# A change to a kernel

A Trainium2 kernel in Tile. Each change is traced through the code before it is run; then its result is given, and at the end why.

## The reference

~~~python
import numpy as np
import jax
import jax.numpy as jnp
def _softmax(x, axis=-1):
    return jax.nn.softmax(x, axis=axis)
def _gelu(x):
    return jax.nn.gelu(x, approximate=True)
def _silu(x):
    return jax.nn.silu(x)
def _sigmoid(x):
    return jax.nn.sigmoid(x)
def _layernorm(x, axis=-1, eps=1e-05):
    m = jnp.mean(x, axis=axis, keepdims=True)
    v = jnp.var(x, axis=axis, keepdims=True)
    return (x - m) / jnp.sqrt(v + eps)
def _scatter_add(tgt, idx, src, axis=0):
    return tgt.at[idx].add(src)
def _segment_sum(src, seg, n):
    return jax.ops.segment_sum(src, seg, n)
kernel_name = 'mk_cond_resid_d1_seqx_r2_324d77'
def setup_inputs(seed: int=0):
    np.random.seed(seed)
    _w = jnp.asarray
    def _rec_inputs():
        import jax
        import jax.numpy as jnp
        _rk = jax.random.key(seed)
        x = 7.22e-05 + 1 * jax.random.normal(jax.random.fold_in(_rk, 1), (16, 512, 1024), jnp.float32)
        _lenS = 512 - jax.random.randint(jax.random.fold_in(_rk, 7), (16,), 0, max(1, 512 // 4) + 1, jnp.int32)
        _lenS2 = 512 - jax.random.randint(jax.random.fold_in(_rk, 8), (16,), 0, max(1, 512 // 4) + 1, jnp.int32)
        cond_2048 = jax.random.bernoulli(jax.random.fold_in(_rk, 11), 0.5063, (16, 1024)).astype(jnp.float32)
        return (x, cond_2048)
    x, cond_2048 = _rec_inputs()
    def _L0_cond_setup():
        import jax, jax.numpy as jnp
        import numpy as np
        NH = 8
        NEG = -1e+30
        key = jax.random.key(seed)
        k1, k2, k3, k4 = jax.random.split(key, 4)
        B, D, T = (4, 512, 1024)
        x = jax.random.normal(k1, (B, D, T), dtype=jnp.float32)
        mask = jax.random.randint(k2, (B, T), 0, 2).astype(jnp.float32)
        lim = float(np.sqrt(6.0 / (D + D)))
        Wq = jax.random.uniform(k3, (D, D), dtype=jnp.float32, minval=-lim, maxval=lim)
        Wo = jax.random.uniform(k4, (D, D), dtype=jnp.float32, minval=-lim, maxval=lim)
        return {'x': x, 'mask': mask, 'Wq': Wq, 'Wo': Wo}
    _L0_cond_all = _L0_cond_setup()
    _L0_cond_in = {k: v for k, v in _L0_cond_all.items() if k in ('Wq', 'Wo')}
    del _L0_cond_all
    return {'x': x, 'cond_2048': cond_2048, 'L0_cond_Wq': _L0_cond_in['Wq'], 'L0_cond_Wo': _L0_cond_in['Wo']}
def reference(x, cond_2048, L0_cond_Wq, L0_cond_Wo):
    import jax
    import jax.numpy as jnp
    def _L0_cond_ref(x, mask, Wq, Wo):
        import jax, jax.numpy as jnp
        import numpy as np
        NH = 8
        NEG = -1e+30
        B, D, T = x.shape
        dk = D // NH
        scale = 1.0 / jnp.sqrt(jnp.asarray(dk, x.dtype))
        xt = jnp.transpose(x, (0, 2, 1))
        q = xt @ Wq.T
        qh = q.reshape(B, T, NH, dk).transpose(0, 2, 1, 3)
        scores = scale * jnp.einsum('bhqd,bhkd->bhqk', qh, qh)
        cmask = mask[:, None, None, :]
        rmask = mask[:, None, :, None]
        logits = (scores * cmask + (1.0 - cmask) * NEG) * rmask
        attn = jax.nn.softmax(logits, axis=-1)
        ctx = jnp.einsum('bhqk,bhkd->bhqd', attn, qh)
        ctx = ctx.transpose(0, 2, 1, 3).reshape(B, T, D)
        out = ctx @ Wo.T
        return jnp.transpose(out, (0, 2, 1))
    x = x + _L0_cond_ref(x, cond_2048, L0_cond_Wq, L0_cond_Wo)
    return x
_drawn_inputs = setup_inputs
def setup_inputs(seed=0):
    import zlib
    import numpy as np
    out = dict(_drawn_inputs(seed))
    spreads = {}
    factors = {}
    for name, (base, spread) in spreads.items():
        noise = np.random.default_rng([zlib.crc32(name.encode()), seed]).standard_normal(out[name].shape)
        drawn = base * np.exp(spread * noise) if base else spread * noise
        out[name] = jnp.asarray(drawn.astype(out[name].dtype))
    for name, factor in factors.items():
        out[name] = (out[name] * factor).astype(out[name].dtype)
    return out
~~~

## The kernel

This version passes the check below. Parts that the changes do not touch are left out, as marked.

~~~python
from contextlib import ExitStack, contextmanager
import numpy as np
import concourse.bacc as bacc
import concourse.bass as bass
import concourse.tile as tile
from concourse import mybir
from concourse.bass_utils import run_bass_kernel_spmd
from concourse.masks import make_identity
F32 = mybir.dt.float32
F32R = mybir.dt.float32r
F16 = mybir.dt.float16
I32 = mybir.dt.int32
AF = mybir.ActivationFunctionType
ALU = mybir.AluOpType
AX = mybir.AxisListType
PS = bass.MemoryType.PSUM
P = 128
D = 512
T = 1024
H = 8
DK = 64
NP = H // 2
DC = D // P
TB = T // P
SCALE = 0.125
NEG = -1.0e30
C = 544
CT = C - 512
CX = 560
HG = H // 2
NB = TB + 1
NMIN = 384
MMAX = 18.0
LIFT = 15 * float(np.log(2.0))
MMIN = 2.0 ** -13
SX = 256.0
SW = 4096.0
XMAX = 32768.0
WMAX = 16384.0
HPO = 300
RATES = {"T": 1.0, "D": 0.65, "A": 0.3, "X": 0.3}
MOST = {"T": 2.0, "D": 1.3, "A": 1.1, "X": 1.0}
APART = 2.4
PB = 6
class Fast:
    def __init__(self, ctx, tc, x, x_nat, mask_t, wq_t, wo_t, out):
# ... lines 47 to 50 left out
        pool = lambda name, bufs, **k: ctx.enter_context(tc.tile_pool(name=name, bufs=bufs, **k))
# ... lines 52 to 56 left out
        self.S = self.ps_s.tile([P, 4 * 512], F32, tag="s", name="pss")
# ... lines 58 to 68 left out
    def sb(self, shape, dt, tag, bufs=1):
        return self.one.tile(shape, dt, tag=tag, bufs=bufs, name=tag)
    def pm(self, shape):
        return self.ps_m.tile(shape, F32, tag="m", name="pm")
    def then(self, i):
        if self.last_pe is not None:
            self.tc.add_manual_dep(i.ins, self.last_pe.name,
                                   mybir.DependencyInfo(mybir.DependencyClass.NoSync, mybir.DependencyReason.DATA),
                                   reason="products keep the order of the text")
        self.last_pe = self.pe = i.ins
        return i
    def mm(self, out, lhsT, rhs, start=True, stop=True):
        return self.then(self.nc.tensor.matmul(out, lhsT=lhsT, rhs=rhs, start=start, stop=stop))
    def tr(self, out, x, ident):
        return self.then(self.nc.tensor.transpose(out, x, ident))
    def setup(self, mask_t):
        nc, const = self.nc, self.const
        B = self.B
        fixed = self.fixed = lambda name, shape, dt=F32: const.tile(shape, dt, name=name)
# ... lines 88 to 95 left out
        def iota(name, shape, pattern, base=0, mult=0, dt=F32):
            t = fixed(name, shape, dt)
            nc.gpsimd.iota(t, pattern=pattern, base=base, channel_multiplier=mult,
                           allow_small_or_imprecise_dtypes=True)
            return t
# ... lines 101 to 157 left out
    def load(self, name, c, half=None, after=None):
        if name not in self.w:
            self.w[name] = tuple(self.fixed("w" + name + k, [P, DC, D], F16) for k in "hl")
        cols = slice(0, D) if half is None else slice(half * D // 2, (half + 1) * D // 2)
        raw = self.sb([P, D], F32, "xa", 16)[:, cols]
        self.once(self.nc.sync.dma_start(out=raw, in_=self.src[name][c * P:(c + 1) * P, cols]), after)
        self.raw[name, c, half] = raw, cols
    def split(self, name, c, half=None):
        self.drip(("s", name), 0.65, lambda: self.split_now(name, c, half), "A")
    def split_now(self, name, c, half):
        nc = self.nc
        raw, cols = self.raw[name, c, half]
        hi, lo = (w[:, c, cols] for w in self.w[name])
        with self.behind(*self.exp):
            nc.scalar.activation(hi, raw, AF.Copy, scale=SW)
        nc.vector.scalar_tensor_tensor(lo, raw, SW, hi, ALU.mult, ALU.subtract)
# ... lines 174 to 195 left out
    def sort(self, b0, b1):
        nc, B = self.nc, self.B - 2
        n, bs = b1 - b0, slice(b0 - 2, b1 - 2)
        mh = self.sb([P, 4, TB], F16, "mhs")[:, :n]
        each = self.sb([P, n, TB, B], F16, "tmp", 2)
        nc.vector.tensor_tensor(each, self.at16[:, bs].unsqueeze(2).broadcast_to([P, n, TB, B]),
                                self.later16.rearrange("p b j -> p j b").unsqueeze(1).broadcast_to([P, n, TB, B]), ALU.mult)
        with nc.allow_low_precision(reason="one of the terms is 0 or 1, the others are 0"):
            nc.vector.tensor_reduce(mh, each, AX.X, ALU.add)
        return mh
    def active(self, b0, b1):
        nc = self.nc
        if b0:
            mh = self.sort(b0, b1)
            self.act = mh, mh
            return
        B = b1 - b0
        mb = self.sb([P, B, TB], F32, "sc", 3)
        nc.vector.tensor_scalar(mb, self.mt[:, b0:b1], 0.5, None, ALU.is_gt)
        mh = self.sb([P, B, TB], F16, "mh")
        nc.vector.tensor_copy(mh, mb)
        self.act = mb, mh
    def slots(self, b0, b1):
        nc = self.nc
        B = b1 - b0
        NC = B * TB
# ... lines 222 to 265 left out
    def facts(self, b0, b1):
        self.facts_sums(b0, b1)
        self.facts_end(b0, b1)
    def facts_sums(self, b0, b1):
        nc = self.nc
        B = b1 - b0
# ... lines 272 to 286 left out
    def facts_end(self, b0, b1):
        nc = self.nc
        B = b1 - b0
        ok = self.ok[:, b0:b1]
        t = self.sb([P, B], F32, "sc", 3)
        pe = self.pm([P, B])
        self.mm(pe, lhsT=self.on16, rhs=self.whole_masks, start=True, stop=True)
        with self.hurry():
            nc.vector.tensor_scalar(t, pe, float(T), None, ALU.is_equal)
        nc.vector.tensor_tensor(ok, ok, t, ALU.mult)
    def hot(self, b):
        nc = self.nc
        self.drip(("h", b), 1.2, lambda: self.hot_now(b))
    def hot_now(self, b):
        nc = self.nc
        ol = self.st[b]["ol"] = self.sb([P, TB, P], F16, "tmp", 2)
        lo = self.lo[:, b]
        self.once(nc.vector.tensor_tensor(ol, self.io128.unsqueeze(1).broadcast_to([P, TB, P]),
                                          lo.unsqueeze(2).broadcast_to([P, TB, P]), ALU.is_equal),
                  self.beat if b > 1 else None)
    def index(self, b):
# ... lines 308 to 317 left out
        with self.behind(i):
            A = s["A"] = self.wide[b]
# ... lines 320 to 331 left out
    def behind(self, *ins):
        with ExitStack() as st:
            for i in ins:
                st.enter_context(self.tc.issue_after(i))
            yield
    def once(self, dma, after):
        if after is not None:
            self.tc.add_manual_dep(dma.ins, after.name,
                                   mybir.DependencyInfo(mybir.DependencyClass.Sync, mybir.DependencyReason.DATA),
                                   reason="other transfers come first")
    def warm(self, n):
        t = self.pm([P, P])
        for _ in range(n):
            self.mm(t, lhsT=self.on16, rhs=self.on16)
    def post(self, transfer, before=None, urgent=True, due=lambda: 0.0):
        if self.paced:
            (self.urgent if urgent else self.spare).append([before, transfer, due])
        else:
            if before:
                before()
            transfer()
    def drip(self, key, cost, f, line="D", wait=0.0):
        if self.paced:
            self.lines[line].append((key, cost, f, self.now + wait))
        else:
            f()
    def pop(self, name, k=0):
        x = self.lines[name].pop(k)
        self.credit[name] -= x[1]
        x[2]()
    def need(self, key):
        for name, line in self.lines.items():
            while True:
                k = next((k for k, x in enumerate(line) if x[0] == key), None)
                if k is None:
                    break
                self.pop(name, k)
    def after(self, t):
        self.idle += t
        self.now += t
        for _ in range(self.pair):
            self.issue()
        for name, line in self.lines.items():
            self.credit[name] = min(self.credit[name] + self.rates[name] * t, MOST[name])
            while True:
                k = next((k for k, x in enumerate(line) if x[3] <= self.now), None)
                if k is None or line[k][1] > self.credit[name]:
                    break
                self.pop(name, k)
# ... lines 381 to 394 left out
    def rows(self, idx, tile):
        n = idx.shape[0]
        with self.behind(*self.pool):
            dma = self.nc.gpsimd.indirect_dma_start(out=tile[:n], out_offset=None, in_=self.x,
                                                    in_offset=bass.IndirectOffsetOnAxis(ap=idx, axis=0))
        self.once(dma, self.beat)
        self.pool = [dma.ins]
        return tile
    def gather(self, b, j):
        self.post(lambda: self.gather_now(b, j))
    def gather_now(self, b, j):
        s = self.st[b]
        if j < 4:
            s["xa"].append(self.rows(s["idx"][:, j:j + 1], self.sb([P, D], F32, "xa", 16)))
        else:
            s["xt"] = self.rows(s["idx"][:s["A"] - 512, 4:5], self.sb([P, D], F32, "xt"))
    def start(self, b):
        s = self.st[b] = {"xa": [], "hl": [], "v": [], "c": [], "xm": [], "ps": {}, "parts": [], "blocks": []}
        s["ms2"] = self.sb([P, 2 * DC], F32, "ms2", 2)
    def load_half(self, b, k, after=None):
        c, h = k // 2, k % 2
        t = self.sb([P, T // 2], F32, *((("xm", 2), ("ub", 2), ("xi", 4), ("xi", 4))[k // 2 if b < 2 else 0]))
        self.once(self.nc.sync.dma_start(out=t, in_=self.x_nat[b, c * P:(c + 1) * P, h * T // 2:(h + 1) * T // 2]), after)
        self.st[b]["xm"].append(t)
    def sum_half(self, b, k):
        self.drip(("m", b), 1.0, lambda: self.sum_now(b, k), "A")
    def sum_now(self, b, k):
        s = self.st[b]
        with self.behind(*self.exp):
            self.nc.scalar.activation(s["xm"][k], s["xm"][k], AF.Copy, accum_out=s["ms2"][:, k:k + 1])
    def load_all(self, b, c, after=None):
        if c == 0:
            self.st[b]["row"] = self.nc.values_load(self.first_row[0:1, b - 2:b - 1], engines=[mybir.EngineType.SP], min_val=0,
                                                    max_val=self.B - 1, skip_runtime_bounds_check_because="a rank's batch is one of all")
        t = self.sb([P, T], F32, "xm", 2)
        src = self.x_nat[bass.ds(self.st[b]["row"], 1), c * P:(c + 1) * P, :].rearrange("o p t -> (o p) t")
        self.once(self.nc.sync.dma_start(out=t, in_=src), after)
        self.st[b]["xm"].append(t)
    def hurry(self):
        return self.tc.high_priority(offset=HPO)
    def xsplit(self, b, dst, src, scaled=False):
        nc = self.nc
        xh, xl = self.X[b % 2][:, :DC], self.X[b % 2][:, DC:]
        with self.hurry():
            if scaled:
                nc.vector.tensor_copy(xh[dst], src)
                nc.vector.tensor_tensor(xl[dst], src, xh[dst], ALU.subtract)
            else:
                self.last_xa = nc.scalar.activation(xh[dst], src, AF.Copy, scale=SX).ins
                self.last_xs = nc.vector.scalar_tensor_tensor(xl[dst], src, SX, xh[dst], ALU.mult, ALU.subtract).ins
    def range_x(self, b, c):
        self.drip(("r", b), 0.65, lambda: self.range_now(b, c))
    def range_now(self, b, c):
        nc, s = self.nc, self.st[b]
        if c == 0:
            s["top4"] = self.sb([P, DC], F32, "top4", 2)
        self.once(nc.vector.tensor_reduce(s["top4"][:, c:c + 1], self.X[b % 2][:, c, :s["A"] + 1], AX.X, ALU.max, apply_absolute_value=True),
                  self.beat)
        if c == DC - 1:
            nc.vector.tensor_reduce(self.big[:, b:b + 1], s["top4"], AX.X, ALU.max)
    def range_w(self, name, c):
        self.drip(("w", name), 0.65, lambda: self.range_w_now(name, c))
    def range_w_now(self, name, c):
        k = self.B + DC * "qo".index(name) + c
        self.once(self.nc.vector.tensor_reduce(self.big[:, k:k + 1], self.w[name][0][:, c, :], AX.X, ALU.max, apply_absolute_value=True),
                  self.beat)
    def ranges(self):
        nc, B = self.nc, self.B
        ok = self.sb([P, B + 2 * DC], F16, "okr")
        nc.vector.tensor_scalar(ok[:, :B], self.big[:, :B], XMAX, None, ALU.is_le)
        nc.vector.tensor_scalar(ok[:, B:], self.big[:, B:], WMAX, None, ALU.is_le)
        pe = self.pm([P, B + 2 * DC])
        self.mm(pe, lhsT=self.on16, rhs=ok)
        least = self.sb([P, 1], F32, "okl")
        nc.vector.tensor_reduce(least, pe, AX.X, ALU.min)
        nc.vector.tensor_scalar(least, least, float(P), None, ALU.is_equal)
        nc.vector.tensor_scalar(self.ok, self.ok, least, None, ALU.mult)
    def xt(self, b, k):
        nc, s = self.nc, self.st[b]
        A = s["A"]
# ... lines 475 to 477 left out
        if k == 3:
            self.drip(("x", b), 0.1, lambda: self.mean_x(b), "X", 5.0)
        if n:
            x = s["xa"][k] if k < 4 else s["xt"]
# ... lines 482 to 495 left out
            else:
                self.drip(("x", b), 0.9, lambda: self.turn_x(b, k, n, x), "X")
    def turn_x(self, b, k, n, x):
        nc, s = self.nc, self.st[b]
        hs = s["hs"][:n, k:k + 1]
        t = self.sb([P, 2, D], F16, "v16" if b == 1 and k in (2, 3) else "xs", 2)
        with self.behind(*self.exp):
            nc.scalar.activation(t[:n, 0], x[:n], AF.Copy, scale=hs)
        nc.vector.scalar_tensor_tensor(t[:n, 1], x[:n], hs, t[:n, 0], ALU.mult, ALU.subtract)
        nc.sync.dma_start(out=self.X[b % 2][:, :, k * P:k * P + n], in_=t[:n].rearrange("p k d -> p (k d)"), transpose=True)
    def mean_x(self, b):
        self.need(("m", b))
        nc, s = self.nc, self.st[b]
        A = s["A"]
# ... lines 510 to 518 left out
    def query(self, b, e, g):
        nc, s = self.nc, self.st[b]
        A = s["A"]
# ... lines 522 to 550 left out
    def columns(self, g):
        if "ct" not in g:
            g["ct"] = self.sb([P, NP, P], F16, "cth"), self.sb([P, NP, P], F16, "ctl")
        return g["ct"]
# ... lines 555 to 578 left out
    def value_sum(self, b, e):
        s = self.st[b]
        def add():
            self.once(self.nc.vector.tensor_tensor(s["v"][e], s["parts"][e][:, 0], s["parts"][e][:, 1], ALU.add), self.beat)
        def square_after():
            self.need(("va", b, e))
            with self.behind(*self.exp), self.hurry() if b == 1 else ExitStack():
                self.squares(b, e)
        early = b > 1 and e < 3
        self.drip(("va", b, e), 0.65, add, "D", 9.0 if early else 6.0 if b > 1 else 5.5)
        self.drip(("v", b, e), 0.65, square_after, "A" if b > 1 else "T", 11.0 if early else 7.5 if b > 1 else 6.2)
    def squares(self, b, e):
        nc, s = self.nc, self.st[b]
        v = s["v"][e]
        sq = self.sb([P, 4 * P], F32, "tmp", 2)
        nc.scalar.activation(sq, v.rearrange("p k d -> p (k d)"), AF.Square)
        nc.vector.tensor_reduce(s["sd"][:, e, :], sq.rearrange("p (k d) -> p k d", d=DK), AX.X, ALU.add)
    def tails(self, b, es):
# ... lines 597 to 606 left out
        for e in es:
            self.drip(("t", b), 0.6, lambda e=e: self.tail(b, e))
    def tail(self, b, e):
        nc, s = self.nc, self.st[b]
        A, n = s["A"], s["nt"]
        nc.vector.tensor_tensor(s["tk"][:, e].rearrange("p t (h n) -> p t h n", h=2),
                                s["hl"][e][:, :, 512:512 + n].unsqueeze(2).broadcast_to([P, 2, 2, n]),
                                self.half.unsqueeze(1).unsqueeze(3).broadcast_to([P, 2, 2, n]), ALU.mult)
# ... lines 615 to 634 left out
    def peaks(self, b, es):
        nc, s = self.nc, self.st[b]
        for e in es:
            self.need(("v", b, e))
        g = slice(es[0], es[-1] + 1)
        sm = self.smcol[:, 2 * es[0]:2 * es[-1] + 2].rearrange("p (e h) -> p e h", h=2)
        with self.hurry():
            nc.vector.tensor_reduce(sm, s["sd"][:, g, :].rearrange("p e (k h) -> p e h k", h=2), AX.X, ALU.max)
            if s["nt"]:
                nc.vector.tensor_tensor(sm, sm, s["sdt"][:, g], ALU.max)
    def top(self, b, es):
        nc, s = self.nc, self.st[b]
        pt = self.pm([P, P])
        self.tr(pt, self.smcol, self.ident)
        m = s["m"] = self.sb([P, 1], F32, "m", 2)
        with self.hurry():
            nc.vector.tensor_reduce(m, pt, AX.X, ALU.max)
    def bottom(self, b, es):
# ... lines 653 to 676 left out
        if last:
            corr = s["corr"][:, :H + (0 if not nt else j)]
            self.drip(("c", b), 0.3, lambda: self.padding(b, corr, nm[:, :H + (0 if not nt else j)]), "A", 4.0)
    def padding(self, b, corr, nm):
        with self.behind(*self.exp):
            self.nc.scalar.activation(corr, nm, AF.Exp)
        self.nc.vector.tensor_scalar(corr, corr, self.npad[:, b:b + 1], None, ALU.mult)
    def pieces(self, off, A):
        cut = -(-off // 512) * 512
        if cut == off:
            cut += 512
        return [(0, min(A, cut - off))] + ([(cut - off, A)] if cut - off < A else [])
    def sums(self, b):
        s = self.st[b]
        if "z" not in s:
            s["z"] = self.sb([P, H, 4], F32, "z", 2)
            s["zt"] = self.sb([P, 2], F32, "zt", 2)
    def scores(self, b, p, half, between=None):
        nc, s = self.nc, self.st[b]
        self.sums(b)
        hl = s["hl"][p]
        bank = lambda k, h: self.S[:, (2 * h + k) * 512:(2 * h + k + 1) * 512]
        for k in range(2):
            if between and k:
                between()
            block = slice((2 * half + k) * P, (2 * half + k + 1) * P)
            for m, (t, u) in enumerate(((0, 0), (0, 1), (1, 0))):
                for h, rows in enumerate((slice(0, DK), slice(DK, P))):
                    self.beat = self.mm(bank(k, h), lhsT=hl[rows, t, block], rhs=hl[rows, u, :512], start=(m == 0), stop=(m == 2)).ins
        self.exp = []
        for k in range(2):
            i = 2 * half + k
            x = self.sb([P, 2, C], F32, "p", PB)
            for h in range(2):
                self.exp = [nc.scalar.activation(x[:, h, :512], bank(k, h), AF.Exp, bias=s["nm"][:, 2 * p + h:2 * p + h + 1], scale=SCALE,
                                                 accum_out=s["z"][:, 2 * p + h, i:i + 1]).ins]
                s["ps"][p, i, h] = x[:, h]
            if s["nt"]:
                s["blocks"].append((p, i, x))
        self.tail_columns(b)
        self.after(1.7 if b else 4.0)
    def tail_columns(self, b):
        s = self.st[b]
        if "tq" in s:
            for p, i, x in s["blocks"]:
                self.drip(("pc", b, p), 0.2, lambda p=p, i=i, x=x: self.tail_columns_now(b, p, i, x), "T", 3.0)
            s["blocks"] = []
    def tail_columns_now(self, b, p, i, x):
        s = self.st[b]
        w = 2 * s["nt"]
        per = P // w
        at = s["tq"][:, p // per, i, p % per * w:(p % per + 1) * w].rearrange("q (h t) -> q h t", h=2)
        self.nc.vector.tensor_copy(x[:, :, 512:s["A"]], at)
    def tail_turn(self, b):
        nc, s = self.nc, self.st[b]
        n = s["nt"]
        if not n:
            return
        runs = NP * 2 * n // P
        s["tq"] = self.sb([P, 2, 4, P], F32, "tq")
        for j in range(runs):
            pt = self.pm([P, 4, P])
            for i in range(4):
                self.tr(pt[:, i, :], s["tp"][:, j, i * P:(i + 1) * P], self.ident)
            with self.hurry():
                nc.scalar.copy(s["tq"][:, j], pt)
        self.tail_columns(b)
        self.drip(("zs", b), 0.9 * runs, lambda: self.tail_sums(b, runs), "T", 12.0)
    def tail_sums(self, b, runs):
        nc, s = self.nc, self.st[b]
        self.need(("c", b))
        zs = self.sb([P, 4, H], F32, "zs")
        for j in range(runs):
            g = H // runs
            nc.vector.tensor_reduce(zs[:, :, j * g:(j + 1) * g], s["tq"][:, j].rearrange("q i (h t) -> q i h t", t=s["nt"]), AX.X, ALU.add)
        s["zc"] = self.sb([P, H, 4], F32, "zc", 2)
        nc.vector.tensor_tensor(s["zc"], s["corr"][:, :H].unsqueeze(2).broadcast_to([P, H, 4]), zs.rearrange("q i h -> q h i"), ALU.subtract)
    def tail_scores(self, b):
        nc, s = self.nc, self.st[b]
        A, n = s["A"], s["nt"]
        if not n:
            return
        self.sums(b)
        w = 2 * n
        per = P // w
        for j in range(NP // per):
            o = 1024 * j + 512 - A // 2
            for x, y in self.pieces(o, A):
                for m, (t, u) in enumerate(((0, 0), (0, 1), (1, 0))):
                    for r in range(per):
                        e = j * per + r
                        self.beat = self.mm(self.S[r * w:(r + 1) * w, o + x:o + y], lhsT=s["tk"][:, e, t, :], rhs=s["hl"][e][:, u, x:y],
                                            start=(m == 0), stop=(m == 2)).ins
        s["tp"] = self.sb([P, 2, C], F32, "p", PB)
        for j in range(NP // per):
            o = 1024 * j + 512 - A // 2
            t = s["tp"][:, j, :A]
            nc.scalar.activation(t, self.S[:, o:o + A], AF.Exp, bias=s["nm"][:, H + j:H + j + 1], scale=SCALE,
                                 accum_out=s["zt"][:, j:j + 1])
            self.drip(("th", b), 1.0, lambda j=j, t=t: self.tail_halves(b, j, t), "T", 1.0 + 0.9 * j)
    def tail_halves(self, b, j, t):
        nc, s = self.nc, self.st[b]
        A, n = s["A"], s["nt"]
        w = 2 * n
        per = P // w
        th = self.sb([P, 2, C], F16, "th", 2)[:, :, :A]
        nc.vector.tensor_copy(th[:, 0], t)
        nc.vector.tensor_tensor(th[:, 1], t, th[:, 0], ALU.subtract)
        runs = NP // per
        if j == 0:
            s["td"] = self.dram.tile([runs, P, 2, A], F16, tag="td%d" % A, name="td")
        nc.sync.dma_start(out=s["td"][j], in_=th)
    def tail_spread(self, b):
        nc, s = self.nc, self.st[b]
        A, n = s["A"], s["nt"]
        if not n:
            return
        self.need(("th", b))
        w = 2 * n
        s["pt"] = self.sb([P, NP, C], F16, "pt")
        if n == CT:
            s["pu"] = self.sb([P, NP, C], F16, "pu")[:DK]
            low = s["pu"][:, :, :A]
        else:
            low = s["pt"][2 * w:3 * w, :, :A]
        src = s["td"].rearrange("j (r w) t a -> t w (j r) a", w=w)
        for k in range(2):
            nc.sync.dma_start(out=s["pt"][k * w:(k + 1) * w, :, :A], in_=src[0])
        s["spread"] = nc.sync.dma_start(out=low, in_=src[1])
    def attend(self, b, p):
        nc, s = self.nc, self.st[b]
        A, nt = s["A"], s["nt"]
        CH = A // 2
        self.need(("va", b, p))
        self.need(("pc", b, p))
        if p == 0:
            self.need(("pt", b))
        c = self.sb([P, C], F32, "c", 5)
        po = []
        def leave(g):
            with self.hurry():
                nc.scalar.copy(c[:, g * CH:(g + 1) * CH], po[g])
        for g in range(2):
            cols = slice(g * CH, (g + 1) * CH)
            po.append(self.pm([P, CH]))
            for i in range(4):
                for k in range(2):
                    self.mm(po[g][k * DK:(k + 1) * DK], lhsT=s["v"][p][:, i, k * DK:(k + 1) * DK], rhs=s["ps"][p, i, k][:, cols],
                            start=(i == 0), stop=(i == 3 and not nt))
            if not nt:
                leave(g)
            self.after(2.0)
        if b == 0 and p == 0:
            self.warm(20)
        n = min(6 * nt, P)
        parts = [("pt", n)] + [("pu", DK)] * (nt == CT) if nt else []
        for k, (name, rows) in enumerate(parts):
            end = k == len(parts) - 1
            for g in range(2):
                self.mm(po[g], lhsT=s["vt"][:rows, p], rhs=s[name][:rows, p, g * CH:(g + 1) * CH], start=False, stop=end)
                if end:
                    leave(g)
        s["c"].append(c)
    def recip_sums(self, b, es):
        nc, s = self.nc, self.st[b]
        self.need(("c", b))
        self.need(("zs", b))
        nt, corr = s["nt"], s["corr"]
        lo, hi = 2 * es[0], 2 * es[-1] + 2
        r = self.rcol[:, 4 * lo:4 * hi]
        m = r.rearrange("p (h k) -> p h k", k=4)
        with self.hurry():
            more = s["zc"][:, lo:hi] if nt else corr[:, lo:hi].unsqueeze(2).broadcast_to([P, hi - lo, 4])
            nc.vector.tensor_tensor(m, s["z"][:, lo:hi, :], more, ALU.subtract)
            j = 0
            if nt and hi == H:
                j = 2 if nt == CT else 1
                nc.vector.tensor_tensor(self.rcol[:, 32:32 + j], s["zt"][:, :j], corr[:, H:H + j], ALU.subtract)
            q = self.rcol[:, 4 * lo:4 * hi + j]
            nc.vector.tensor_scalar(q, q, 1e-35, 1.0 / SX, ALU.max, ALU.mult)
            nc.vector.reciprocal(q, q)
            nc.vector.tensor_tensor(m, m, self.hit[:, b, :4].unsqueeze(1).broadcast_to([P, hi - lo, 4]), ALU.mult)
            if j:
                t = self.rcol[:, 32:32 + j]
                nc.vector.tensor_tensor(t, t, s["hitt"].broadcast_to([P, j]), ALU.mult)
    def recip_rows(self, b, es):
        nc, s = self.nc, self.st[b]
        A, nt = s["A"], s["nt"]
        pt = self.pm([P, P])
        self.tr(pt, self.rcol, self.ident)
        rr = self.sb([34, P], F32, "rr", 2)
        with self.hurry():
            nc.vector.tensor_copy(rr, pt[:34])
        rd = self.dram.tile([34, P], F32, tag="rd", name="rd")
        nc.sync.dma_start(out=rd, in_=rr)
        if es[0] == 0:
            s["rb"] = self.sb([P, NP, C], F32, "rb")
        rb = s["rb"]
        g = slice(es[0], es[-1] + 1)
        for e in ((0, 2), (2, NP)) if b == self.B - 2 else ((0, NP),):
            for k in range(2):
                rows = slice(k * DK, (k + 1) * DK)
                src = rd[:32, :].rearrange("(p k i) t -> k p (i t)", k=2, i=4)[k:k + 1, slice(*e)]
                nc.sync.dma_start(out=rb[rows, slice(*e), :512], in_=src.broadcast_to([DK, e[1] - e[0], 512]))
        for k in range(2 if nt else 0):
            rows = slice(k * DK, (k + 1) * DK)
            src = rd[32:34, :].rearrange("j t -> (j t)")[:H * nt].rearrange("(p k t) -> k p t", k=2, t=nt)[k:k + 1, g]
            nc.sync.dma_start(out=rb[rows, g, 512:A], in_=src.broadcast_to([DK, len(es), nt]))
    def recip_last(self, b, p):
        s = self.st[b]
        self.recip_sums(b, [p])
        r = self.pm([P, 512])
        for i in range(4):
            for k in range(2):
                c = 4 * (2 * p + k) + i
                self.mm(r[k * DK:(k + 1) * DK, i * P:(i + 1) * P], lhsT=self.rcol[:, c:c + 1].broadcast_to([P, DK]), rhs=self.ident)
        s.setdefault("rp", {})[p] = r
        paced, self.paced = self.paced, False
        self.norm(b, p)
        self.paced = paced
    def norm(self, b, p):
        nc, s = self.nc, self.st[b]
        if p == 0:
            over = b == self.B - 1
            s["ch"] = self.sb([P, NP, 512], F16, "pt" if over else "ch")
            s["cl"] = self.sb([P, NP, 512], F16, "pu" if over else "cl")
        self.drip(("n", b, p), 0.9, lambda: self.norm_scale(b, p))
        self.drip(("n", b, p), 1.1, lambda: self.norm_split(b, p))
    def norm_scale(self, b, p):
        nc, s = self.nc, self.st[b]
        A = s["A"]
        c = s["c"][p]
        self.once(nc.vector.tensor_tensor(c[:, :A], c[:, :A], s["rp"][p] if "rp" in s else s["rb"][:, p, :A], ALU.mult), self.beat)
        nc.vector.scalar_tensor_tensor(c[:, NMIN:A], s["nh"], s["mq"][:, p:p + 1], c[:, NMIN:A], ALU.mult, ALU.add)
    def norm_split(self, b, p):
        nc, s = self.nc, self.st[b]
        c = s["c"][p]
        ch, cl = s["ch"][:, p, :], s["cl"][:, p, :]
        self.once(nc.vector.tensor_copy(ch, c[:, :512]), self.beat)
        nc.vector.tensor_tensor(cl, c[:, :512], ch, ALU.subtract)
        if s["nt"]:
            o = self.group[b]["at"][b]
            th, tl = (t[:, p, o:o + s["nt"]] for t in self.columns(self.group[b]))
            nc.vector.tensor_copy(th, c[:, 512:s["A"]])
            nc.vector.tensor_tensor(tl, c[:, 512:s["A"]], th, ALU.subtract)
    def product(self, ch, cl, cols, po=None, es=range(DC)):
        if po is None:
            po = self.pm([P, D])
        self.need(("s", "o"))
        wh, wl = self.w["o"]
        for e in es:
            for k, (a, w) in enumerate(((ch, wh), (ch, wl), (cl, wh))):
                self.beat = self.mm(po[:cols.stop - cols.start], lhsT=a[:, e, cols], rhs=w[:, e, :],
                                    start=(e == 0 and k == 0), stop=(e == DC - 1 and k == 2)).ins
        return po
    def plus(self, x, po):
        self.nc.vector.scalar_tensor_tensor(x, po, 1.0 / (SX * SW), x, ALU.mult, ALU.add)
    def project(self, b, i, *part):
        s = self.st[b]
        for p in range(NP):
            self.need(("n", b, p))
        po = self.product(s["ch"], s["cl"], slice(i * P, (i + 1) * P), *part)
        x = s["xa"][i]
        with self.hurry():
            self.plus(x, po)
        self.after(2.6)
        self.scatter(s["idx"][:, i:i + 1], x)
    def late(self, b, j, tag="xi", bufs=4):
        s = self.st[b]
        self.post(lambda: self.late_now(s, b, j, *(("xg", 1) if j == 4 else (tag, bufs))), urgent=j == 4)
    def late_now(self, s, b, j, tag, bufs):
        g = self.group.get(b)
        idx = g["tails"][:g["n"]] if j == 4 else s["idx"][:P if j < 8 else T - s["A"] - 3 * P, j:j + 1]
        s.setdefault("due", {})[j] = self.now + 7.0
        s.setdefault("xi", {})[j] = self.rows(idx, self.sb([P, D], F32, tag, bufs)), idx
    def project_tail(self, b, *part):
        nc, s = self.nc, self.st[b]
        for p in range(NP):
            self.need(("n", b, p))
        g = self.group[b]
        n = g["n"]
        m = n + len(g["means"])
        po = self.product(*g["ct"], slice(0, m), *part)
        us = self.sb([P, D], F32, "tmp", 2)
        g["ud"] = self.dram.tile([len(g["means"]), D], F32, tag="ud%d" % len(g["means"]), name="ud")
        with self.hurry():
            nc.scalar.activation(us[:m], po[:m], AF.Copy, scale=1.0 / (SX * SW))
            nc.sync.dma_start(out=g["ud"], in_=us[n:m])
            x, idx = s["xi"][4]
            self.plus(x[:n], po[:n])
        self.scatter(idx, x[:n])
    def unit(self, b):
        g = self.mean_group[b]
        k = b - g["means"][0]
        ub = self.st[b]["ub"] = self.sb([P, D], F32, "ub", 2)
        self.nc.sync.dma_start(out=ub, in_=g["ud"][k:k + 1, :].broadcast_to([P, D]))
    def rest(self, b, j):
        s = self.st[b]
        def add():
            x, idx = s["xi"][j]
            n = idx.shape[0]
            self.once(self.nc.vector.tensor_tensor(x[:n], x[:n], s["ub"][:n], ALU.add), self.beat)
        def leave():
            x, idx = s["xi"][j]
            self.scatter_now(idx, x[:idx.shape[0]])
        self.post(leave, add, False, lambda: s["due"][j])
    def scatter(self, idx, x):
        self.post(lambda: self.scatter_now(idx, x))
    def scatter_now(self, idx, x):
        with self.behind(*(() if self.pool and self.pool[0] in self.scatters else self.pool)):
            dma = self.nc.gpsimd.indirect_dma_start(out=self.out, out_offset=bass.IndirectOffsetOnAxis(ap=idx, axis=0),
                                                    in_=x, in_offset=None)
        self.once(dma, self.beat)
        i = dma.ins
        self.tc.declare_no_dep(i, group="scatter", reason="the slots of all batches are different rows")
        self.tc.add_to_no_dep_group("scatter", i)
        self.scatters.append(i)
        self.pool = [i]
    def last(self, b):
        s = self.st[b]
        self.paced = False
        self.attend(b, 3)
        pos = [self.S[:, i * 512:(i + 1) * 512] for i in range(2)] + [self.pm([P, 512]) for _ in range(2)]
        part = lambda i, es: self.product(s["ch"], s["cl"], slice(i * P, (i + 1) * P), pos[i], es)
        part(0, range(3))
        self.recip_last(b, 3)
        part(2, range(3))
        part(1, range(3))
        while self.urgent or self.spare:
            self.issue()
        for i in (0, 2, 1):
            self.project(b, i, pos[i], range(3, DC))
        part(3, range(3))
        self.project(b, 3, pos[3], range(3, DC))
    def run(self, flag):
        B = self.B
        ALL, LOW, HIGH = [0, 1, 2, 3], [0, 1], [2, 3]
        self.group, self.mean_group = {}, {}
        tails = []
        for e in (2, 6, 10, B - 3):
            g = {"at": {}, "n": 0, "means": range(len(self.mean_group), min(e + 3, B))}
            for b in range(len(self.group), e + 1):
                g["at"][b], g["n"] = g["n"], g["n"] + self.wide[b] - 512
                self.group[b] = g
            self.mean_group.update({b: g for b in g["means"]})
            tails.append(e + 1)
        tiles = [(b, j) for b in range(B - 3) for j in range(5, 9)]
        count = [5 if b < 8 or b >= B - 4 else 4 for b in range(4, B - 1)]
        count[-1] += len(tiles) - sum(count)
        groups = [(2, 4), (4, 8), (8, 11), (11, B - 2), (B - 2, B)]
        for b in range(2):
            self.start(b)
        for c in range(DC):
            self.load("q", c, 0)
        self.active(0, 2)
        self.slots(0, 2)
        self.warm(36)
        self.hot(0)
        self.index(0)
        for j in range(5):
            self.gather(0, j)
        for k in range(2 * DC):
            self.load_half(0, k)
        for k in range(2 * DC):
            self.sum_half(0, k)
        with self.behind(self.st[0]["at"]):
            for c in range(DC):
                self.split("q", c, 0)
            with self.hurry():
                self.order()
            self.setup2()
        self.warm(60)
        for k in range(3):
            self.xt(0, k)
            self.warm(8)
        for c in range(DC):
            self.load("q", c, 1, self.pe)
        for k in range(2 * DC):
            self.load_half(1, k, self.pe)
        self.query(0, 0, 0)
        self.xt(0, 3)
        self.xt(0, 4)
        self.facts(0, 2)
        self.query(0, 1, 0)
        self.query(0, 0, 1)
        with self.behind(self.last_xs):
            self.hot(1)
            self.index(1)
        self.query(0, 1, 1)
        self.value(0, 0)
        for j in range(4 if self.wide[1] == 512 else 5):
            self.gather(1, j)
        for c in range(DC):
            self.split("q", c, 1)
        self.query(0, 2, 0)
        self.value(0, 1)
        sums = lambda k: [self.sum_half(1, j) for j in (k, k + 1)]
        sums(0)
        self.tails(0, LOW)
        self.tail_value(0, LOW)
        self.peaks(0, LOW)
        self.query(0, 2, 1)
        sums(2)
        self.xt(1, 0)
        self.xt(1, 1)
        self.query(0, 3, 0)
        self.top(0, LOW)
        sums(4)
        self.value(0, 2)
        self.xt(1, 2)
        self.bottom(0, LOW)
        sums(6)
        first_top = self.st[0]["top"]
        self.xt(1, 3)
        for c in range(DC):
            self.load("o", c, None, first_top)
        self.paced = True
        L = lambda f, *a: lambda: f(*a)
        Q = lambda n, e, g: L(self.query, n, e, g)
        for b in range(B + 1):
            o, n, a = b - 1, b + 1, b + 2
            if b == B:
                self.last(o)
                break
            self.rates["X"] = RATES["X"] if b else 0.45
            if b == B - 2:
                self.many = 0
            if b == B - 1:
# ... lines 1105 to 1129 left out
            if b > 1:
                fill[0] += [L(self.drip, ("pt", b), 0.1, L(self.tail_spread, b), "T", 2.0)]
            for p in range(3):
                fill[2 * p + 2].insert(0, L(self.attend, b, p))
            after = [[], []]
            free = [("xm", 2)] * 2 + [("xs", 2)] * 2
            if n < B:
# ... lines 1137 to 1147 left out
                V = lambda e: L(self.value, n, e)
# ... lines 1149 to 1200 left out
            elif b:
                P_ = [L(self.project, o, i) for i in range(4)]
# ... lines 1203 to 1230 left out
        bad = self.const.tile([1, 1], F32, name="bad")
        self.nc.vector.tensor_reduce(bad, self.ok[0:1, :], AX.X, ALU.add)
        self.nc.vector.tensor_scalar(flag, bad, -1.0, float(B), ALU.mult, ALU.add)
def general_batch(tc, pools, consts, b, x, mask, out):
# ... lines 1235 to 1238 left out
    xt = big.tile([P, TB, D], F32, name="g_xt")
    nc.sync.dma_start(out=xt, in_=x[bs].rearrange("o (j p) d -> p (o j) d", p=P))
    cm = big.tile([P, T], F32, name="g_cm")
    nc.scalar.dma_start(out=cm, in_=mask[bs].broadcast_to([P, T]))
    rm = small.tile([P, TB], F32, name="g_rm")
    with nc.allow_non_contiguous_dma(reason="mask by token"):
        nc.scalar.dma_start(out=rm, in_=mask[bs].rearrange("o (j p) -> p (o j)", p=P))
    neg = big.tile([P, T], F32, name="g_neg")
    nc.vector.tensor_scalar(neg, cm, -1.0, -NEG, ALU.add, ALU.mult)
    xT = big.tile([P, DC, T], F32, name="g_xT")
    for c in range(DC):
        for g in range(2):
            pt = ps_t.tile([P, 4, P], F32, name="g_pt")
# ... lines 1252 to 1254 left out
    qT = big.tile([P, DC, T], F32, name="g_qT")
    for e in range(DC):
        for g in range(2):
            pq = ps_o.tile([P, 512], F32, name="g_po")
# ... lines 1259 to 1262 left out
    v = big.tile([P, TB, D], F32, name="g_v")
    for j in range(TB):
        pt = ps_t.tile([P, 4, P], F32, name="g_pt")
# ... lines 1266 to 1268 left out
    for i in range(TB):
        ctx = wrk.tile([P, D], F32, name="g_ctx")
        for h in range(H):
            r0, e = (h % 2) * DK, h // 2
            ps = ps_s.tile([P, T], F32, name="g_ps")
# ... lines 1274 to 1276 left out
            lg = wrk.tile([P, T], F32, name="g_lg")
# ... lines 1278 to 1280 left out
            mx = small.tile([P, 1], F32, name="g_mx")
            nc.vector.tensor_reduce(mx, lg, AX.X, ALU.max)
            nmx = small.tile([P, 1], F32, name="g_nmx")
            nc.vector.tensor_scalar(nmx, mx, -1.0, None, ALU.mult)
            z = small.tile([P, 1], F32, name="g_z")
            p = wrk.tile([P, T], F32, name="g_p")
            nc.scalar.activation(p, lg, AF.Exp, bias=nmx, scale=1.0, accum_out=z)
            rz = small.tile([P, 1], F32, name="g_rz")
            nc.vector.reciprocal(rz, z)
            pT = wrk.tile([P, TB, P], F32, name="g_pT")
            for g in range(2):
                pt = ps_t.tile([P, 4, P], F32, name="g_pt")
# ... lines 1293 to 1295 left out
            pc = ps_o.tile([P, DK], F32, name="g_pc")
# ... lines 1297 to 1300 left out
        cT = wrk.tile([P, 4, P], F32, name="g_cT")
        pt = ps_t.tile([P, 4, P], F32, name="g_pt")
# ... lines 1303 to 1305 left out
        po = ps_o.tile([P, 512], F32, name="g_po")
        for e in range(DC):
            nc.tensor.matmul(po, lhsT=cT[:, e, :], rhs=wo[:, e, :], start=(e == 0), stop=(e == DC - 1))
        ot = wrk.tile([P, D], F32, name="g_ot")
        nc.vector.tensor_tensor(ot, po, xt[:, i, :], ALU.add)
        nc.sync.dma_start(out=out[bs, i * P:(i + 1) * P, :].rearrange("o p d -> (o p) d"), in_=ot)
def general(tc, x, mask, wq_t, wo_t, out, B):
# ... lines 1313 to 1315 left out
    with ExitStack() as c:
        pool = lambda name, bufs, **k: c.enter_context(tc.tile_pool(name=name, bufs=bufs, **k))
# ... lines 1318 to 1320 left out
        ident = k.tile([P, P], F32, name="g_ident")
        make_identity(nc, ident)
        wq = k.tile([P, DC, D], F32, name="g_wq")
        nc.sync.dma_start(out=wq, in_=wq_t.rearrange("(c p) e -> p c e", p=P))
        wo = k.tile([P, DC, D], F32, name="g_wo")
# ... lines 1326 to 1328 left out
def attention_kernel(tc, x, x_nat, mask_t, mask, wq_t, wo_t, out):
    nc = tc.nc
    B = x.shape[0] // T
    with tc.tile_pool(name="flag", bufs=1) as fp:
        flag = fp.tile([1, 1], I32, name="flag")
# ... lines 1334 to 1337 left out
        with tc.If(bad > 0):
            first = nc.vector.memset(flag, 0)
            for i in fast.scatters:
                tc.add_manual_dep(first.ins, i.name, mybir.DependencyInfo(mybir.DependencyClass.Sync, mybir.DependencyReason.DATA),
                                  reason="the rows are written again")
            general(tc, x, mask, wq_t, wo_t, out, B)
def arrays_of(x, cond_2048, L0_cond_Wq, L0_cond_Wo):
    B = x.shape[0]
    return {
        "x_in": np.ascontiguousarray(np.transpose(x, (0, 2, 1))).reshape(B * T, D),
        "x_nat_in": np.ascontiguousarray(x),
        "mask_t_in": np.ascontiguousarray(np.transpose(cond_2048.reshape(B, TB, P), (2, 0, 1))),
        "mask_in": np.ascontiguousarray(cond_2048),
        "wq_in": np.ascontiguousarray(np.transpose(L0_cond_Wq)),
        "wo_in": np.ascontiguousarray(np.transpose(L0_cond_Wo)),
    }
def kernel(x, cond_2048, L0_cond_Wq, L0_cond_Wo):
    nc = bacc.Bacc("TRN2", target_bir_lowering=False, num_devices=1, dynamic_dma_scratch_size=4096)
    arrays = arrays_of(x, cond_2048, L0_cond_Wq, L0_cond_Wo)
    aps = [nc.dram_tensor(n, a.shape, mybir.dt.from_np(a.dtype), kind="ExternalInput").ap() for n, a in arrays.items()]
    out = nc.dram_tensor("y_out", arrays["x_in"].shape, F32, kind="ExternalOutput").ap()
    with tile.TileContext(nc) as tc:
        attention_kernel(tc, *aps, out)
    r = run_bass_kernel_spmd(nc, [arrays], core_ids=[0])
    B, d, t = x.shape
    return np.ascontiguousarray(np.transpose(r.results[0]["y_out"].reshape(B, t, d), (0, 2, 1)))
~~~

## The check

Each version is built for the chip and then run in the instruction-level simulator with its race detector on. The run must end, and the outputs must be finite and agree with the reference within bounds. A version can fail by a data race, a semaphore race, a deadlock, NaN or inf, wrong values, a read of memory that it has not written, or a refusal by the build. The simulator fills memory that was never written with NaN and refuses most reads of bytes that still belong to an earlier tile. Tile gives a tile its slot at its first write; tiles of one tag take their slots in the order in which the code first writes them, while other ready work may be reordered; a deadlock over slots is found when the kernel is built.

## Change 1, to the kernel above

~~~diff
--- before.py
+++ after.py
@@ -900,7 +900,7 @@
             over = b == self.B - 1
             s["ch"] = self.sb([P, NP, 512], F16, "pt" if over else "ch")
             s["cl"] = self.sb([P, NP, 512], F16, "pu" if over else "cl")
-        self.drip(("n", b, p), 0.9, lambda: self.norm_scale(b, p))
+        self.drip(("n", b, p), 0.9, lambda: self.norm_scale(b, p), "D", 4.0 if p == 0 else 0.0)
         self.drip(("n", b, p), 1.1, lambda: self.norm_split(b, p))
     def norm_scale(self, b, p):
         nc, s = self.nc, self.st[b]
~~~

### Trace

1. Diff inventory. One hunk, in `norm`: the drip of `norm_scale` gains line `"D"` (already the default) and a wait of 4.0 when `p == 0`, else 0.0. The drip of `norm_split` keeps wait 0.0. Indirectly touched: `c` (tag "c", 5 slots), `s["ch"]`, `s["cl"]` and the tail columns `cth`/`ctl`. No shape, bank, semaphore or tag changes.

2. What the queue does with the wait. `drip` appends `(key, cost, f, self.now + wait)`. `after` picks `next((k for k, x in enumerate(line) if x[3] <= self.now), None)`, which is the first ready entry and not the head. An entry whose time lies ahead is passed over, so entries of one key are not kept in order by `after`.

3. Hand run, `norm(b, 0)` at now = N. Line D gains `(("n",b,0), 0.9, scale, N+4.0)` and then `(("n",b,0), 1.1, split, N)`. At the next `after(2.0)`, now = N+2.0: scale fails `x[3] <= self.now`, split passes. Its test is `line[k][1] > self.credit[name]`. Credit D gains 0.65 * 2.0 = 1.3 and is capped at `MOST["D"]` = 1.3. From credit 0 that is 1.3, and 1.1 fits. The split is popped first. With `after(1.7)` the gain is 1.105, which also fits from 0.

4. Can older work hold split back until N+4.0? Printed D costs per batch are hot 1.2, four `range_x` 2.6, four `va` 2.6 and norms 8.0, about 14.4. The clock per batch gains at least 8 * 1.7 from `scores`, 8 * 2.0 from `attend` and 4 * 2.6 from `project`, 40 units, so credit of about 26. The line is not saturated. Some `norm` calls stand in left-out lines of `run`, so exact neighbours are unseen, but over more than a dozen paced batches an escape each time is not credible.

5. Does `need` restore the order? `need(("n", b, p))` pops the first matching entry, hence scale before split, but only if both are still queued. `project` and `project_tail` call it; once split has been taken by `after`, it can only pop the late scale. `recip_last` sets `self.paced = False` around `norm`, so `norm` from `recip_last` is immediate and ordered. That covers at least p = 3 of the last batch. For p = 1 and 2 the waits are 0.0 and scale stays ahead of split.

6. What the early split reads. `leave` has written `c[:, g * CH:(g + 1) * CH]` from `po`, so the bytes are written; no unwritten read. Tile follows the new text order: split reads `c`, and the later scale writes `c` after it. No race and no slot cycle follows. `self.once(..., self.beat)` points to an already emitted product, so the added edge runs forward.

7. Values. Split copies the raw `c` into `ch`, and `cl = c - ch`. The later `tensor_tensor(c, c, rb, MULT)` reaches nobody, because `product` reads only `ch`, `cl` and the tail columns. Pair 0, two heads, enters the output projection without the factor SX/z and without the `nh * mq` term. Could `ok` send the run to `general`? Printed flags test masks and X/W ranges, not `c`, so nothing printed rescues it.

8. Finite or not? `ch` is F16, with largest finite value 65504. `bottom`, which sets `nm`, is left out. The constant `LIFT` is 15 ln 2, a factor 2^15, and `tail_halves` stores exponentials in F16, which such a lift suits. `attend` adds `pt` and `ps` products into one `po`, so both need a common scale. If the peak exponential is near 2^15 = 32768, a component above 2 of the value of the token with the largest norm gives `c` above 65536. Wq has variance lim^2/3 = 0.00195, times 512 gives components near unit variance; among 64 components of the largest token one above 2 is expected.

9. Consequence under that scale: `ch` = inf, `cl` = c - inf = -inf, and `product` sums inf and -inf terms over e, giving NaN in the projected rows. Under an unlifted scale the outcome would be finite but wrong values, since the division by z is missing.

10. Weighing. The reversal of scale and split for p = 0 follows from `after` and is practically certain; it is not a race, since Tile orders what the text emits. Between non-finite and merely wrong, the lift of 2^15 against F16's limit tips toward overflow, with `bottom` unseen. The forecast is a failure, by inf in `ch`/`cl` and NaN in the output, with wrong finite values the close second.

Verdict before the run: it produces NaN or inf (chance of passing: 3 in 100).

### Result

The version produced NaN or inf.

~~~text
NonfiniteError: ch_1727 has 16 nonfinite elements, 0.0244140625%
~~~

## Trying a fix

Steps 3, 8 and 9 found this: ch_1727 is `s["ch"]`; 16 elements at 0.0244140625% make 65536, one pair's 128 by 512 slice. The split needs the scale's wait. `last` also reads pairs 0 to 2 without `need`, so it gets a guard.

~~~diff
--- before.py
+++ after.py
@@ -902,5 +902,5 @@
             s["cl"] = self.sb([P, NP, 512], F16, "pu" if over else "cl")
         self.drip(("n", b, p), 0.9, lambda: self.norm_scale(b, p), "D", 4.0 if p == 0 else 0.0)
-        self.drip(("n", b, p), 1.1, lambda: self.norm_split(b, p))
+        self.drip(("n", b, p), 1.1, lambda: self.norm_split(b, p), "D", 4.0 if p == 0 else 0.0)
     def norm_scale(self, b, p):
         nc, s = self.nc, self.st[b]
@@ -998,4 +998,6 @@
         self.attend(b, 3)
         pos = [self.S[:, i * 512:(i + 1) * 512] for i in range(2)] + [self.pm([P, 512]) for _ in range(2)]
+        for p in range(3):
+            self.need(("n", b, p))
         part = lambda i, es: self.product(s["ch"], s["cl"], slice(i * P, (i + 1) * P), pos[i], es)
         part(0, range(3))
~~~

Both entries of pair 0 now carry the same time, so `after` meets the scale first and breaks if its credit is short; `need` keeps that order too. No tile or byte is added. The wait holds `c`, `rb` and likely `mq` and `nh` longer, and a left-out reuse of a slot could close a cycle, but `project` flushes the key. The loop in `last` does nothing when nothing is queued. A pass is likely. Chance of passing: 88 in 100.

The patched version passed the check.

The pass shows that the two equal waits remove the overflow in `ch`. This cures the fault and keeps the change: `norm_scale` of pair 0 still waits 4.0, and `norm_split` gives up its earlier due time. The `need` loop in `last` was not tested alone, and whether pairs 0 to 2 can still be queued there rests on left-out lines. The forecast's worry about reused slots did not come true; the patched version was not run on a chip.

## Why change 1 failed

`after` keeps two entries of one key in order only while the later one is not due earlier: it passes over an entry whose time lies ahead, but stops at a due one that lacks credit. Before the change both waits were 0.0, so `norm_scale` always stood first. Tile orders only what is emitted. A chip would be harmed: the emitted program itself projects unnormalised sums for pair 0.

The trace in hindsight. Steps 2 and 3 decided it, and both hold. Step 4 miscounts: its 1.2 + 2.6 + 2.6 + 8.0 = 14.4 leaves out the drips of `tails`, which are printed on the default line `"D"` at 0.6 each, up to 4 * 0.6 = 2.4 per batch, and the few of `range_w` at 0.65. With the tails the sum is 16.8, still below 40 * 0.65 = 26, so its conclusion stands.

Step 8 rested on a guess, since `bottom` and `query` are partly left out: neither the peak near 2^15 nor the scale of the value is printed. The result settles that doubt as to overflow, which only a few elements reached. Step 4 leaned on unseen `norm` calls in `run`; the failure shows that at least one batch did not escape the reversal. The NaN after `cl` in step 9 was not seen, since the check stopped at `ch`.

To carry over. When a delay is added to one of two dependent entries in a queue that emits the first entry that is due, check that the dependent entry cannot become due earlier. Tile then orders the accesses as emitted, so such a reversal shows as bad values, or as a read of unwritten memory where the earlier step alone writes the bytes, and not as a race.
